# A change to a kernel

A Trainium2 kernel in raw Bass for eight cores. Each change is traced through the code before it is run; then its result is given, and at the end why.

## The inputs

From the reference program:

~~~python
kernel_name = 'mk_seq_preln_d1_jaxref_1024_656095'
def setup_inputs(seed: int = 0):
    np.random.seed(seed)
    _w = jnp.asarray
    def _L0_attn_setup():
        import jax, jax.numpy as jnp
        import numpy as np
        B, S, D = (4, 2048, 1024)
        KD, VD = (1024, 1024)
        key = jax.random.key(seed)
        ks = jax.random.split(key, 9)
        sc_in = 1.0 / np.sqrt(D)
        sc_v = 1.0 / np.sqrt(VD)
        return {'x': jax.random.normal(ks[0], (B, S, D), dtype=jnp.float32), 'Wq': jax.random.normal(ks[1], (KD, D), dtype=jnp.float32) * sc_in, 'bq': jax.random.normal(ks[2], (KD,), dtype=jnp.float32) * 0.01, 'Wk': jax.random.normal(ks[3], (KD, D), dtype=jnp.float32) * sc_in, 'bk': jax.random.normal(ks[4], (KD,), dtype=jnp.float32) * 0.01, 'Wv': jax.random.normal(ks[5], (VD, D), dtype=jnp.float32) * sc_in, 'bv': jax.random.normal(ks[6], (VD,), dtype=jnp.float32) * 0.01, 'Wo': jax.random.normal(ks[7], (D, VD), dtype=jnp.float32) * sc_v, 'bo': jax.random.normal(ks[8], (D,), dtype=jnp.float32) * 0.01}
    _L0_attn_in = _L0_attn_setup()
    def _L0_ffn_setup():
        import jax, jax.numpy as jnp
        import numpy as np
        DIM = 1024
        def _reference_tuple_inner(x, W_r, W_k, W_v, mu_r, mu_k):
            B, T, C = x.shape
            x_prev = jnp.concatenate([jnp.zeros((B, 1, C), x.dtype), x[:, :-1, :]], axis=1)
            xr = mu_r * x + (1.0 - mu_r) * x_prev
            xk = mu_k * x + (1.0 - mu_k) * x_prev
            r = jax.nn.sigmoid(jnp.einsum('btc,dc->btd', xr, W_r))
            k = jnp.einsum('btc,dc->btd', xk, W_k)
            k_act = jnp.square(jax.nn.relu(k))
            out = r * jnp.einsum('btc,dc->btd', k_act, W_v)
            new_state = x[:, -1, :]
            return (out, new_state)
        key = jax.random.key(seed)
        ks = jax.random.split(key, 6)
        B, T, C = (8, 2048, DIM)
        x = jax.random.normal(ks[0], (B, T, C), dtype=jnp.float32)
        s = 1.0 / np.sqrt(C)
        W_r = jax.random.uniform(ks[1], (C, C), jnp.float32, -s, s)
        W_k = jax.random.uniform(ks[2], (C, C), jnp.float32, -s, s)
        W_v = jax.random.uniform(ks[3], (C, C), jnp.float32, -s, s)
        mu_r = jax.random.uniform(ks[4], (C,), jnp.float32)
        mu_k = jax.random.uniform(ks[5], (C,), jnp.float32)
        return {'x': x, 'W_r': W_r, 'W_k': W_k, 'W_v': W_v, 'mu_r': mu_r, 'mu_k': mu_k}
    _L0_ffn_in = _L0_ffn_setup()
    _d = {
        "L0_attn_x": _L0_attn_in["x"],
        "L0_attn_Wq": _L0_attn_in["Wq"],
        "L0_attn_bq": _L0_attn_in["bq"],
        "L0_attn_Wk": _L0_attn_in["Wk"],
        "L0_attn_bk": _L0_attn_in["bk"],
        "L0_attn_Wv": _L0_attn_in["Wv"],
        "L0_attn_bv": _L0_attn_in["bv"],
        "L0_attn_Wo": _L0_attn_in["Wo"],
        "L0_attn_bo": _L0_attn_in["bo"],
        "L0_ffn_W_r": _L0_ffn_in["W_r"],
        "L0_ffn_W_k": _L0_ffn_in["W_k"],
        "L0_ffn_W_v": _L0_ffn_in["W_v"],
        "L0_ffn_mu_r": _L0_ffn_in["mu_r"],
        "L0_ffn_mu_k": _L0_ffn_in["mu_k"],
    }
    _x0 = _d["L0_attn_x"]
    _d["L0_attn_x"] = jax.random.normal(jax.random.fold_in(jax.random.key(seed), 1), (8, 4096, 1024), dtype=_x0.dtype)
    del _x0
    return _d
~~~

## The kernel

This version passes the check below. Parts that the changes do not touch are left out, as marked.

~~~python
import numpy as np
import ml_dtypes
import concourse.bass as bass
import concourse.mybir as mybir
from concourse.bass_utils import run_bass_kernel_spmd
F32 = mybir.dt.float32
BF16 = mybir.dt.bfloat16
AF = mybir.ActivationFunctionType
OP = mybir.AluOpType
AX = mybir.AxisListType
D = 1024
NCH = 8
class Region:
    def __init__(self, nc, base, top):
        self.nc = nc
        self.cur = base
        self.top = top
    def t(self, name, shape, dtype):
        per_part = int(np.prod(shape[1:])) * mybir.dt.size(dtype)
        addr = (self.cur + 63) & ~63
        self.cur = addr + per_part
        assert self.cur <= self.top, (
            f"SBUF overflow: {name} ends at {self.cur} > {self.top}")
        return self.nc.alloc_sbuf_tensor_at(name, shape, dtype, offset=addr)
def build_core(S):
    nc = bass.Bass("TRN2", target_bir_lowering=False)
    NU = S // 512
    NBLK = S // 128
    QG = 1024
    NG = S // QG
    SUBS = QG // 128
    TUC = 256
    NU2 = S // TUC
    assert S % QG == 0
    xd = nc.dram_tensor("x", [S, D], F32, kind="ExternalInput")
    wd = {w: nc.dram_tensor(w + "t", [D, D], F32, kind="ExternalInput")
          for w in ("wq", "wk", "wv", "wo", "wr", "wk2", "wv2")}
    bqf = nc.dram_tensor("bqf", [128, 8], F32, kind="ExternalInput")
    bkf = nc.dram_tensor("bkf", [128, 8], F32, kind="ExternalInput")
    bof = nc.dram_tensor("bof", [128, 8], F32, kind="ExternalInput")
    murf = nc.dram_tensor("murf", [128, 8], F32, kind="ExternalInput")
    mukf = nc.dram_tensor("mukf", [128, 8], F32, kind="ExternalInput")
    bvbd = nc.dram_tensor("bvb", [128, D], F32, kind="ExternalInput")
    idbd = nc.dram_tensor("idb", [128, 128], BF16, kind="ExternalInput")
    idfd = nc.dram_tensor("idf", [128, 128], F32, kind="ExternalInput")
    maskd = nc.dram_tensor("mask", [128, 128], F32, kind="ExternalInput")
    epsd = nc.dram_tensor("epsc", [128, 1], F32, kind="ExternalInput")
    yd = nc.dram_tensor("y", [S, D], F32, kind="ExternalOutput")
    sqh = nc.dram_tensor("sqh", [NCH, 128, S], BF16, kind="Internal")
    sql = nc.dram_tensor("sql", [NCH, 128, S], BF16, kind="Internal")
    skh = nc.dram_tensor("skh", [NCH, 128, S], BF16, kind="Internal")
    skl = nc.dram_tensor("skl", [NCH, 128, S], BF16, kind="Internal")
    svh = nc.dram_tensor("svh", [NBLK, 128, D], BF16, kind="Internal")
    svl = nc.dram_tensor("svl", [NBLK, 128, D], BF16, kind="Internal")
    sx1 = nc.dram_tensor("sx1", [NBLK, 128, D], F32, kind="Internal")
    xr3 = xd.ap().rearrange("(n p) m -> n p m", p=128)
    yr3 = yd.ap().rearrange("(n p) m -> n p m", p=128)
    ps_a = nc.alloc_psum_tensor("ps_a", [128, 512], F32)
    ps_b = nc.alloc_psum_tensor("ps_b", [128, 512], F32)
    ps_c = nc.alloc_psum_tensor("ps_c", [128, 1024], F32)
    ps_d = nc.alloc_psum_tensor("ps_d", [128, 1024], F32)
    ps_t1 = nc.alloc_psum_tensor("ps_t1", [128, 1024], BF16)
    ps_t2 = nc.alloc_psum_tensor("ps_t2", [128, 1024], BF16)
# ... lines 64 to 68 left out
    c_idb = nc.alloc_sbuf_tensor("c_idb", [128, 128], BF16)
    c_idf = nc.alloc_sbuf_tensor("c_idf", [128, 128], F32)
    c_mask = nc.alloc_sbuf_tensor("c_mask", [128, 128], F32)
    c_bq = nc.alloc_sbuf_tensor("c_bq", [128, 8], F32)
    c_bk = nc.alloc_sbuf_tensor("c_bk", [128, 8], F32)
    c_bo = nc.alloc_sbuf_tensor("c_bo", [128, 8], F32)
    c_mur = nc.alloc_sbuf_tensor("c_mur", [128, 8], F32)
    c_muk = nc.alloc_sbuf_tensor("c_muk", [128, 8], F32)
    c_bv = nc.alloc_sbuf_tensor("c_bv", [128, D], F32)
    c_eps = nc.alloc_sbuf_tensor("c_eps", [128, 1], F32)
# ... lines 79 to 81 left out
    NCONST = 16 * len(consts)
# ... lines 83 to 126 left out
    a_sb = [rb.t(f"a_sb{i}", [128, 512], F32) for i in range(4)]
    p_sb = [rb.t(f"p_sb{i}", [128, 512], F32) for i in range(2)]
    phi = [rb.t(f"phi{i}", [128, 512], BF16) for i in range(2)]
    plo = [rb.t(f"plo{i}", [128, 512], BF16) for i in range(2)]
    phiT = [rb.t(f"phiT{i}", [128, 512], BF16) for i in range(2)]
    ploT = [rb.t(f"ploT{i}", [128, 512], BF16) for i in range(2)]
# ... lines 133 to 205 left out
    b_p = sem_of("b_p")
    b_phi = sem_of("b_phi")
    b_plo = sem_of("b_plo")
    b_t1 = sem_of("b_t1")
    b_t2 = sem_of("b_t2")
    b_e1 = sem_of("b_e1")
    b_e2 = sem_of("b_e2")
# ... lines 213 to 252 left out
    items = []
    first_item = []
    for g in range(NG):
        first_item.append(len(items))
        for j in range(2 * (g + 1)):
            for s in range(max(0, 4 * j - 8 * g), SUBS):
                qi = g * SUBS + s
                n_k = min(512, (qi + 1) * 128 - j * 512)
                diag = (qi + 1) * 128 - j * 512 <= 512
                items.append((g, j, s, n_k, j == 0, diag))
    first_item.append(len(items))
    chunks = [(g, j) for g in range(NG) for j in range(2 * (g + 1))]
    chunk_no = {gj: n for n, gj in enumerate(chunks)}
# ... lines 266 to 270 left out
    def wsl(t, ki, mo):
        return t.ap()[:, ki * 1024 + mo * 128: ki * 1024 + (mo + 1) * 128]
    def half(t, ki, h):
        return t.ap()[:, ki * 1024 + h * 512: ki * 1024 + (h + 1) * 512]
    def ysl(t, ki):
        return t.ap()[:, ki * 512:(ki + 1) * 512]
    def ysl256(t, ki):
        return t.ap()[:, ki * 256:(ki + 1) * 256]
    def c512(t, k):
        return t.ap()[:, k * 512:(k + 1) * 512]
    def c1024(t, k):
        return t.ap()[:, k * 1024:(k + 1) * 1024]
    wA_names = ("wq", "wk", "wv")
    wC_names = ("wr", "wk2", "wv2")
    def w_rows(name, ki):
        return wd[name].ap().rearrange("(c p) m -> c p m", p=128)[ki]
    YSPLIT = 640
# ... lines 288 to 290 left out
        def load_x(u):
            if u >= 2:
                e.wait_ge(a_tp, 8 * (u - 1))
            for b in range(4):
                e.dma_start(out=c1024(xa[u % 2], b),
                            in_=xr3[u * 4 + b]).then_inc(x_ld[u % 2], 16)
# ... lines 297 to 312 left out
        def load_q(g):
            if g > 0:
                e.wait_ge(o_t, 16 * g)
            for c in range(NCH):
                e.dma_start(out=c1024(qhiT, c),
                            in_=sqh.ap()[c][:, g * QG:(g + 1) * QG]
                            ).then_inc(q_ld, 16)
                e.dma_start(out=c1024(qloT, c),
                            in_=sql.ap()[c][:, g * QG:(g + 1) * QG]
                            ).then_inc(q_ld, 16)
# ... lines 323 to 362 left out
        def load_w(n):
            if n >= 2:
                e.wait_ge(wc_hi, n - 1)
                e.wait_ge(wc_lo, n - 1)
            e.dma_start(out=stgD[n % 2].ap(),
                        in_=w_rows(wC_names[n // 8], n % 8)
                        ).then_inc(wc_ld[n % 2], 16)
        def load_x1(u):
            if u >= 1:
                e.wait_ge(f_y, u)
            for b in range(2):
                e.dma_start(out=c1024(xin, b), in_=sx1.ap()[u * 2 + b]
                            ).then_inc(xin_ld, 16)
            if u >= 2:
                e.wait_ge(y_st[u % 2], 32 * (u // 2))
            for b in range(2):
                e.dma_start(out=c1024(x1c[u % 2], b), in_=sx1.ap()[u * 2 + b]
                            ).then_inc(x1_ld[u % 2], 16)
# ... lines 381 to 390 left out
    def mm24(e, out, w_hi, w_lo, x_hi, x_lo, wf, xf):
        for k in range(NCH):
            e.matmul(out, wf(w_hi, k), xf(x_hi, k), start=(k == 0),
                     stop=False)
            e.matmul(out, wf(w_hi, k), xf(x_lo, k), start=False, stop=False)
            m = e.matmul(out, wf(w_lo, k), xf(x_hi, k), start=False,
                         stop=(k == NCH - 1))
        return m
    def tensor_prog(e):
# ... lines 400 to 450 left out
        def qk(i):
            g, j, s, n_k, first, diag = items[i]
            n = chunk_no[(g, j)]
            li = i - first_item[g]
            if li == 0:
                e.wait_ge(q_ld, 256 * (g + 1))
# ... lines 457 to 462 left out
            else:
                e.wait_ge(a_qkf, 16 * NU)
            out = psS[li % 2].ap()[:, 0:n_k]
            for k in range(NCH):
                qh = qhiT.ap()[:, k * 1024 + s * 128:k * 1024 + (s + 1) * 128]
                ql = qloT.ap()[:, k * 1024 + s * 128:k * 1024 + (s + 1) * 128]
                kh = khiT[n % 2].ap()[:, k * 512:k * 512 + n_k]
                kl = kloT[n % 2].ap()[:, k * 512:k * 512 + n_k]
                e.matmul(out, qh, kh, start=(k == 0), stop=False)
                e.matmul(out, qh, kl, start=False, stop=False)
                m = e.matmul(out, ql, kh, start=False, stop=(k == NCH - 1))
            m.then_inc(b_qk, 1)
        def rest(i):
            g, j, s, n_k, first, diag = items[i]
            n = chunk_no[(g, j)]
            li = i - first_item[g]
            p = li % 2
            nkb = n_k // 128
            e.wait_ge(b_phi, i + 1)
            if li > 0:
                e.wait_ge(b_e1, i)
            elif g > 0:
                e.wait_ge(o_te, 16 * g)
            for kb in range(nkb):
                m = e.transpose(psT[0].ap()[:, kb * 128:(kb + 1) * 128],
                                phi[p].ap()[:, kb * 128:(kb + 1) * 128],
                                c_idb.ap())
            m.then_inc(b_t1, 1)
            e.wait_ge(b_plo, i + 1)
            if li > 0:
                e.wait_ge(b_e2, i)
            for kb in range(nkb):
                m = e.transpose(psT[1].ap()[:, kb * 128:(kb + 1) * 128],
                                plo[p].ap()[:, kb * 128:(kb + 1) * 128],
                                c_idb.ap())
            m.then_inc(b_t2, 1)
            e.wait_ge(b_e1, i + 1)
            e.wait_ge(b_e2, i + 1)
# ... lines 501 to 518 left out
        for g in range(NG):
            i0, i1 = first_item[g], first_item[g + 1]
            for i in range(i0, i0 + 3):
                qk(i)
# ... lines 523 to 568 left out
            if c == 0:
                e.wait_ge(f_y, u + 1)
            t = nt[0]
            nt[0] += 1
            if t >= 2:
                tp_free(t - 2)
            else:
                e.wait_ge(o_e4, 16 * NG)
            for b in range(2):
                m = e.transpose(
                    psS[t % 2].ap()[:, b * 128:(b + 1) * 128],
                    y2c[u % 2].ap()[:, b * 1024 + c * 128:
                                    b * 1024 + (c + 1) * 128], c_idf.ap())
            m.then_inc(f_tp, 1)
        def tp_free(t):
            kind, n = tp_kind[t]
            e.wait_ge(f_ev if kind == "y" else f_x1, n + 1)
        def hfree(n):
            if n < 4:
                e.wait_ge(o_at, 16 * NG)
                return
            u, k = divmod(n - 4, 24)
            done = (f_sig, f_relu, f_of)[k // 8]
            e.wait_ge(done, 8 * u + k % 8 + 1)
        for c in range(NCH):
            chunk(0, c)
        for u in range(NU2):
            p = u % 2
            fi = 0
            for st in range(3):
                if u == 0:
                    e.wait_ge(wc_hi, 8 * (st + 1))
                    e.wait_ge(wc_lo, 8 * (st + 1))
                for mo in range(NCH):
                    n = 24 * u + 8 * st + mo
                    hfree(n)
                    out = psH[n % 4][:, 0:256]
                    x_hi = (xr_hi[p], xk_hi[p], k2_hi)[st]
                    x_lo = (xr_lo[p], xk_lo[p], k2_lo)[st]
                    for k in range(NCH):
                        if mo == 0 and st == 0:
                            e.wait_ge(f_hi, 16 * u + 2 * k + 2)
                            e.wait_ge(f_lo, 16 * u + 2 * k + 2)
                        if mo == 0 and st == 2:
                            e.wait_ge(f_kh, 8 * u + k + 1)
                            e.wait_ge(f_kl, 8 * u + k + 1)
                        e.matmul(out, wsl(wC_hi[st], k, mo), ysl256(x_hi, k),
                                 start=(k == 0), stop=False)
                        e.matmul(out, wsl(wC_hi[st], k, mo), ysl256(x_lo, k),
                                 start=False, stop=False)
                        m = e.matmul(out, wsl(wC_lo[st], k, mo),
                                     ysl256(x_hi, k), start=False,
                                     stop=(k == NCH - 1))
                    m.then_inc((f_r, f_k, f_v)[st], 1)
                    if st == 2:
                        e.wait_ge(f_of, 8 * u + mo + 1)
                        t = nt[0]
                        nt[0] += 1
                        tp_free(t - 2)
                        for b in range(2):
                            m = e.transpose(
                                psS[t % 2].ap()[:, b * 128:(b + 1) * 128],
                                of32.ap()[:, b * 128:(b + 1) * 128],
                                c_idf.ap())
                        m.then_inc(f_tb, 1)
                    if fi % 3 == 2 and u + 1 < NU2:
                        chunk(u + 1, fi // 3)
                    fi += 1
    def c_psS(i):
        return psS[i].ap()
    tp_kind = [("y", c) for c in range(8)]
    for u in range(NU2):
        fi = 0
        for st in range(3):
            for mo in range(NCH):
                if st == 2:
                    tp_kind.append(("o", 8 * u + mo))
                if fi % 3 == 2 and u + 1 < NU2:
                    tp_kind.append(("y", 8 * (u + 1) + fi // 3))
                fi += 1
    tp_slot = {kn: t for t, kn in enumerate(tp_kind)}
    def vector_prog(e):
        e.wait_ge(c_ld, NCONST)
        def ln_a(u):
            x = xa[u % 2]
            e.wait_ge(x_ld[u % 2], 64 * (u // 2 + 1))
            for b in range(4):
                for h in range(2):
                    e.bn_stats(bnA.ap()[:, (b * 2 + h) * 6:
                                        (b * 2 + h + 1) * 6],
                               x.ap()[:, b * 1024 + h * 512:
                                      b * 1024 + (h + 1) * 512])
            e.drain()
            for b in range(4):
                e.bn_aggr(mvA.ap()[:, b * 2:(b + 1) * 2],
                          bnA.ap()[:, b * 12:(b + 1) * 12]).then_inc(a_mv, 1)
            e.wait_ge(a_sq, u + 1)
            e.reciprocal(rinvA.ap(), rstA.ap())
            e.drain()
            for b in range(4):
                m = e.tensor_scalar(c1024(x, b), c1024(x, b),
                                    mvA.ap()[:, b * 2:b * 2 + 1],
                                    rinvA.ap()[:, b:b + 1],
                                    op0=OP.subtract, op1=OP.mult)
            m.then_inc(a_y, 1)
        def front_a(u):
            if u > 0:
                e.wait_ge(a_ylo_g, u)
            for c in range(NCH):
                e.wait_ge(a_tp, 8 * u + c + 1)
                e.tensor_copy(c512(yT, c), psS[c % 2].ap()
                              ).then_inc(a_ev, 1)
            e.drain()
            e.tensor_copy(yT_hi.ap(), yT.ap()).then_inc(a_yhi, 1)
            e.drain()
            e.tensor_tensor(yT_lo.ap()[:, YSPLIT:4096],
                            yT.ap()[:, YSPLIT:4096],
                            yT_hi.ap()[:, YSPLIT:4096],
                            op=OP.subtract).then_inc(a_ylo_v, 1)
        def back_a(u):
            for mo in range(16):
                i = 16 * u + mo
                p = i % 2
                if i >= 2:
                    e.wait_ge(a_sth[p], 16 * (i // 2))
                    e.wait_ge(a_stl[p], 16 * (i // 2))
                    e.wait_ge(a_qkl, i - 1)
                e.wait_ge(a_qk, i + 1)
                bias = c_bq if mo < 8 else c_bk
                e.tensor_scalar(qk_f[p].ap(), psS[p].ap(),
                                bias.ap()[:, mo % 8:mo % 8 + 1], None,
                                op0=OP.add).then_inc(a_qkf, 1)
                e.drain()
                e.tensor_copy(qk_h[p].ap(), qk_f[p].ap()).then_inc(a_qkh, 1)
            for b in range(4):
                i = 4 * u + b
                p = i % 2
                if i >= 2:
                    e.wait_ge(a_svh[p], 16 * (i // 2))
                    e.wait_ge(a_svl[p], 16 * (i // 2))
                    e.wait_ge(a_vl, i - 1)
                e.wait_ge(a_v, i + 1)
                e.tensor_tensor(v_f[p].ap(), psO[p].ap(), c_bv.ap(),
                                op=OP.add).then_inc(a_vf, 1)
                e.drain()
                e.tensor_copy(v_h[p].ap(), v_f[p].ap()).then_inc(a_vh, 1)
        ln_a(0)
        front_a(0)
        if NU > 1:
            ln_a(1)
        back_a(0)
        for u in range(1, NU):
            front_a(u)
            if u + 1 < NU:
                ln_a(u + 1)
            back_a(u)
        for n in range(8):
            e.wait_ge(wo_ld[n % 2], 16 * (n // 2 + 1))
            e.tensor_copy(c1024(wo_hi, n), stgC[n % 2].ap()).then_inc(wo_h, 1)
            e.drain()
            e.tensor_tensor(wo_lo.ap()[:, n * 1024 + 512:(n + 1) * 1024],
                            stgC[n % 2].ap()[:, 512:1024],
                            wo_hi.ap()[:, n * 1024 + 512:(n + 1) * 1024],
                            op=OP.subtract).then_inc(wo_v, 1)
        sub_ph = [0] * SUBS
        for i, (g, j, s, n_k, first, diag) in enumerate(items):
            li = i - first_item[g]
            p = li % 2
            a = a_sb[li % 4].ap()
            if li == 0:
                sub_ph = [0] * SUBS
            e.wait_ge(b_abs, i + 1)
            if diag:
                e.tensor_tensor(a[:, n_k - 128:n_k], a[:, n_k - 128:n_k],
                                c_mask.ap(), op=OP.add)
                e.drain()
            c_old = 2 * s + sub_ph[s]
            c_new = 2 * s + 1 - sub_ph[s]
            sub_ph[s] = 1 - sub_ph[s]
            if i > 0:
                e.wait_ge(b_p, i)
            if first:
                e.tensor_reduce(nmr.ap()[:, c_new:c_new + 1], a[:, 0:n_k],
                                axis=AX.X, op=OP.max, negate=True)
                e.drain()
            else:
                e.tensor_scalar(js.ap()[:, 0:n_k], a[:, 0:n_k], -1.0,
                                nmr.ap()[:, c_old:c_old + 1], op0=OP.mult,
                                op1=OP.min,
                                accum_out=nmr.ap()[:, c_new:c_new + 1])
                e.drain()
                e.tensor_tensor(nmnew.ap()[:, 1:2],
                                nmr.ap()[:, c_new:c_new + 1],
                                nmr.ap()[:, c_old:c_old + 1],
                                op=OP.subtract)
            e.tensor_scalar(nm32.ap(), nmr.ap()[:, c_new:c_new + 1], 1.0 / 32,
                            None, op0=OP.mult).then_inc(b_st, 1)
            e.wait_ge(b_p, i + 1)
            e.tensor_copy(phi[p].ap()[:, 0:n_k], p_sb[p].ap()[:, 0:n_k]
                          ).then_inc(b_phi, 1)
            e.wait_ge(b_t1, i + 1)
            e.tensor_copy(phiT[p].ap()[:, 0:n_k], psT[0].ap()[:, 0:n_k]
                          ).then_inc(b_e1, 1)
            e.wait_ge(b_t2, i + 1)
            e.tensor_copy(ploT[p].ap()[:, 0:n_k], psT[1].ap()[:, 0:n_k]
                          ).then_inc(b_e2, 1)
            e.wait_ge(b_pv, i + 1)
            osl = c1024(o_sb, s)
            lsl = lr.ap()[:, s:s + 1]
            if first:
                if li == 0 and g > 0:
                    e.wait_ge(o_mm, 16 * g)
                e.tensor_copy(osl, psO[p].ap()).then_inc(b_o, 1)
                e.tensor_copy(lsl, lpart[p].ap()).then_inc(b_l, 1)
            else:
                e.scalar_tensor_tensor(osl, osl, alph[p].ap(), psO[p].ap(),
                                       op0=OP.mult, op1=OP.add
                                       ).then_inc(b_o, 1)
                e.scalar_tensor_tensor(lsl, lsl, alph[p].ap(), lpart[p].ap(),
                                       op0=OP.mult, op1=OP.add
                                       ).then_inc(b_l, 1)
            if diag:
                e.drain()
                e.reciprocal(linv.ap(), lsl)
                e.drain()
                e.tensor_scalar(osl, osl, linv.ap(), None, op0=OP.mult
                                ).then_inc(b_n, 1)
                e.drain()
            if i + 1 == first_item[g + 1]:
                for t in range(16):
                    c = t % 8
                    if t == 0:
                        e.wait_ge(o_l, 8 * (g + 1))
                        e.wait_ge(o_h, 8 * (g + 1))
                    e.wait_ge(o_t, 16 * g + t + 1)
                    dst = (oTb_hi, oTb_lo)[t // 8]
                    e.tensor_copy(c1024(dst, c), psT[t % 2].ap()
                                  ).then_inc(o_te, 1)
                for t in range(16 * g, 16 * (g + 1)):
                    mo = t % 8
                    e.wait_ge(o_mm, t + 1)
                    if t >= 2:
                        e.wait_ge(o_t4, t - 1)
                    e.tensor_scalar(at_bk[t % 2].ap(), psH[t % 4],
                                    c_bo.ap()[:, mo:mo + 1], None,
                                    op0=OP.add).then_inc(o_at, 1)
                    e.wait_ge(o_t4, t + 1)
                    if t >= 2:
                        e.wait_ge(o_acc[t % 2], 16 * (t // 2))
                    e.tensor_copy(at_bk2[t % 2].ap(), psS[t % 2].ap()
                                  ).then_inc(o_e4, 1)
        e.wait_ge(o_acc[0], 16 * 8 * NG)
        e.wait_ge(o_acc[1], 16 * 8 * NG)
        e.memset(sliv.ap(), 0.0)
        def ln_c(u):
            e.wait_ge(xin_ld, 32 * (u + 1))
            for b in range(2):
                for h in range(2):
                    e.bn_stats(bnD.ap()[:, (b * 2 + h) * 6:
                                        (b * 2 + h + 1) * 6],
                               xin.ap()[:, b * 1024 + h * 512:
                                        b * 1024 + (h + 1) * 512])
            e.drain()
            for b in range(2):
                e.bn_aggr(mvD.ap()[:, b * 2:(b + 1) * 2],
                          bnD.ap()[:, b * 12:(b + 1) * 12]).then_inc(f_mv, 1)
            e.wait_ge(f_sq, u + 1)
            e.reciprocal(rinvD.ap(), rstD.ap())
            e.drain()
            for b in range(2):
                m = e.tensor_scalar(c1024(y2c[u % 2], b), c1024(xin, b),
                                    mvD.ap()[:, b * 2:b * 2 + 1],
                                    rinvD.ap()[:, b:b + 1],
                                    op0=OP.subtract, op1=OP.mult)
            m.then_inc(f_y, 1)
        def chunk(u, c):
            n = 8 * u + c
            yc = y2Tc[c % 2].ap()
            t = tp_slot[("y", n)]
            if c == 0 and u >= 2:
                e.wait_ge(f_k, 8 * (u - 1))
            if n >= 2:
                e.wait_ge(f_lo, 2 * (n - 1))
            e.drain()
            e.tensor_copy(yc[:, 0:1], sliv.ap()[:, c:c + 1])
            e.wait_ge(f_tp, n + 1)
            e.tensor_copy(yc[:, 1:257], psS[t % 2].ap()[:, 0:256]
                          ).then_inc(f_ev, 1)
            e.drain()
            e.tensor_copy(sliv.ap()[:, c:c + 1], yc[:, 256:257])
            e.tensor_tensor(d1c.ap(), yc[:, 1:257], yc[:, 0:256],
                            op=OP.subtract)
            e.drain()
            e.scalar_tensor_tensor(xrf[c % 2].ap(), d1c.ap(),
                                   c_mur.ap()[:, c:c + 1], yc[:, 0:256],
                                   op0=OP.mult, op1=OP.add)
            e.scalar_tensor_tensor(xkf[c % 2].ap(), d1c.ap(),
                                   c_muk.ap()[:, c:c + 1], yc[:, 0:256],
                                   op0=OP.mult, op1=OP.add)
            e.drain()
            e.tensor_copy(ysl256(xr_hi[u % 2], c), xrf[c % 2].ap()
                          ).then_inc(f_hi, 1)
            e.tensor_copy(ysl256(xk_hi[u % 2], c), xkf[c % 2].ap()
                          ).then_inc(f_hi, 1)
        ln_c(0)
        for c in range(NCH):
            chunk(0, c)
        for u in range(NU2):
            p = u % 2
            if u + 1 < NU2:
                ln_c(u + 1)
            fi = 0
            for st in range(3):
                if st == 2:
                    e.wait_ge(x1_ld[p], 32 * (u // 2 + 1))
                for mo in range(NCH):
                    n = 24 * u + 8 * st + mo
                    if st == 1:
                        e.wait_ge(f_t, 8 * u + mo + 1)
                        e.tensor_copy(ysl256(k2_hi, mo), t_sb[mo % 2].ap()
                                      ).then_inc(f_kh, 1)
                    if st == 2:
                        t = tp_slot[("o", 8 * u + mo)]
                        e.wait_ge(f_v, 8 * u + mo + 1)
                        e.wait_ge(f_sig, 8 * u + mo + 1)
                        e.tensor_tensor(of32.ap(), psH[n % 4][:, 0:256],
                                        y2c_r(u, mo), op=OP.mult
                                        ).then_inc(f_of, 1)
                        e.wait_ge(f_tb, 8 * u + mo + 1)
                        xs = bass.AP(x1c[p], mo * 128,
                                     [[2048, 128], [1024, 2], [1, 128]])
                        ps3 = bass.AP(psS[t % 2], 0,
                                      [[512, 128], [128, 2], [1, 128]])
                        e.tensor_tensor(xs, ps3, xs, op=OP.add
                                        ).then_inc(f_x1, 1)
                    if fi % 3 == 2 and u + 1 < NU2:
                        chunk(u + 1, fi // 3)
                    fi += 1
    def y2c_r(u, mo):
        return ysl256(y2c[u % 2], mo)
    def scalar_prog(e):
        e.wait_ge(c_ld, NCONST)
        def sqrt_a(u):
            e.wait_ge(a_mv, 4 * (u + 1))
            if u > 0:
                e.wait_ge(a_y, u)
            e.activation(rstA.ap(), bass.AP(mvA, 1, [[8, 128], [2, 4]]),
                         AF.Sqrt, bias=c_eps.ap()).then_inc(a_sq, 1)
        sqrt_a(0)
        for n in range(24):
            e.wait_ge(wa_ld[n % 3], 16 * (n // 3 + 1))
            e.copy(c1024(wA_hi[n // 8], n % 8), stgA[n % 3].ap()
                   ).then_inc(wa_hi, 1)
        sqrt_a(1)
        for u in range(NU):
            if u >= 1 and u + 1 < NU:
                sqrt_a(u + 1)
            for mo in range(16):
                i = 16 * u + mo
                p = i % 2
                dst_h, dst_l = ((sqh, sql), (skh, skl))[mo // 8]
                cols = slice(u * 512, (u + 1) * 512)
                e.wait_ge(a_qkh, i + 1)
                e.dma_start(out=dst_h.ap()[mo % 8][:, cols], in_=qk_h[p].ap()
                            ).then_inc(a_sth[p], 16)
                e.wait_ge(a_qkl, i + 1)
                e.dma_start(out=dst_l.ap()[mo % 8][:, cols], in_=qk_l[p].ap()
                            ).then_inc(a_stl[p], 16)
            for b in range(4):
                i = 4 * u + b
                p = i % 2
                e.wait_ge(a_vh, i + 1)
                e.dma_start(out=svh.ap()[i], in_=v_h[p].ap()
                            ).then_inc(a_svh[p], 16)
                e.wait_ge(a_vl, i + 1)
                e.dma_start(out=svl.ap()[i], in_=v_l[p].ap()
                            ).then_inc(a_svl[p], 16)
        def abs_of(i):
            g, j, s, n_k, first, diag = items[i]
            li = i - first_item[g]
            e.wait_ge(b_qk, i + 1)
            e.activation(a_sb[li % 4].ap()[:, 0:n_k],
                         psS[li % 2].ap()[:, 0:n_k], AF.Abs
                         ).then_inc(b_abs, 1)
        for p in range(2):
            e.wait_ge(a_svl[p], 16 * 2 * NU)
            e.wait_ge(a_stl[p], 16 * 8 * NU)
            e.wait_ge(a_svh[p], 16 * 2 * NU)
            e.wait_ge(a_sth[p], 16 * 8 * NU)
        for g in range(NG):
            i0, i1 = first_item[g], first_item[g + 1]
            abs_of(i0)
            abs_of(i0 + 1)
            for i in range(i0, i1):
                _, j, s, n_k, first, diag = items[i]
                p = (i - i0) % 2
                if i + 2 < i1:
                    abs_of(i + 2)
                e.wait_ge(b_st, i + 1)
                if i >= 2:
                    e.wait_ge(b_l, i - 1)
                    e.wait_ge(b_plo, i - 1)
                if not first:
                    e.activation(alph[p].ap(), nmnew.ap()[:, 1:2], AF.Exp,
                                 scale=1.0 / 32)
                e.activation(p_sb[p].ap()[:, 0:n_k],
                             a_sb[(i - i0) % 4].ap()[:, 0:n_k], AF.Exp,
                             scale=1.0 / 32, bias=nm32.ap(),
                             accum_out=lpart[p].ap()).then_inc(b_p, 1)
            e.wait_ge(b_n, SUBS * (g + 1))
            e.wait_ge(b_qk, i1)
            for c in range(NCH):
                e.copy(bass.AP(o_hi, c * 128, [[8192, 128], [1024, 8],
                                               [1, 128]]),
                       bass.AP(o_sb, c * 128, [[8192, 128], [1024, 8],
                                               [1, 128]])).then_inc(o_h, 1)
        def sqrt_c(u):
            e.wait_ge(f_mv, 2 * (u + 1))
            if u > 0:
                e.wait_ge(f_y, u)
            e.activation(rstD.ap(), bass.AP(mvD, 1, [[4, 128], [2, 2]]),
                         AF.Sqrt, bias=c_eps.ap()).then_inc(f_sq, 1)
        def w_hi_c(n):
            e.wait_ge(wc_ld[n % 2], 16 * (n // 2 + 1))
            e.copy(c1024(wC_hi[n // 8], n % 8), stgD[n % 2].ap()
                   ).then_inc(wc_hi, 1)
        sqrt_c(0)
        for n in range(16):
            w_hi_c(n)
        for u in range(NU2):
            p = u % 2
            if u + 1 < NU2:
                sqrt_c(u + 1)
            for st in range(2):
                if u == 0 and st == 1:
                    for n in range(16, 24):
                        w_hi_c(n)
                for mo in range(NCH):
                    n = 24 * u + 8 * st + mo
                    ps = psH[n % 4][:, 0:256]
                    k = 8 * u + mo
                    if st == 0:
                        e.wait_ge(f_r, k + 1)
                        e.activation(y2c_r(u, mo), ps, AF.Sigmoid
                                     ).then_inc(f_sig, 1)
                        continue
                    e.wait_ge(f_k, k + 1)
                    if k >= 2:
                        e.wait_ge(f_t, k - 1)
                    e.activation(e_sb[mo % 2].ap(), ps, AF.Relu
                                 ).then_inc(f_relu, 1)
                    e.wait_ge(f_relu, k + 1)
                    if k >= 2:
                        e.wait_ge(f_kh, k - 1)
                        e.wait_ge(f_kl, k - 1)
                    e.activation(t_sb[mo % 2].ap(), e_sb[mo % 2].ap(),
                                 AF.Square).then_inc(f_t, 1)
            e.wait_ge(f_x1, 8 * (u + 1))
            for b in range(2):
                e.dma_start(out=yr3[u * 2 + b], in_=c1024(x1c[p], b)
                            ).then_inc(y_st[p], 16)
    def gpsimd_prog(e):
        e.wait_ge(c_ld, NCONST)
        def w_lo(n):
            w, k = n // 8, n % 8
            e.wait_ge(wa_hi, n + 1)
            e.tensor_tensor(c1024(wA_lo[w], k), stgA[n % 3].ap(),
                            c1024(wA_hi[w], k), op=OP.subtract
                            ).then_inc(wa_lo, 1)
        def y_lo(u):
            e.wait_ge(a_yhi, u + 1)
            e.tensor_tensor(yT_lo.ap()[:, 0:YSPLIT], yT.ap()[:, 0:YSPLIT],
                            yT_hi.ap()[:, 0:YSPLIT], op=OP.subtract
                            ).then_inc(a_ylo_g, 1)
        y_lo(0)
        for n in range(24):
            w_lo(n)
        for u in range(NU):
            if u > 0:
                y_lo(u)
            for mo in range(16):
                i = 16 * u + mo
                p = i % 2
                e.wait_ge(a_qkh, i + 1)
                if i >= 2:
                    e.wait_ge(a_stl[p], 16 * (i // 2))
                e.tensor_tensor(qk_l[p].ap(), qk_f[p].ap(), qk_h[p].ap(),
                                op=OP.subtract).then_inc(a_qkl, 1)
            for b in range(4):
                i = 4 * u + b
                p = i % 2
                e.wait_ge(a_vh, i + 1)
                if i >= 2:
                    e.wait_ge(a_svl[p], 16 * (i // 2))
                e.tensor_tensor(v_l[p].ap(), v_f[p].ap(), v_h[p].ap(),
                                op=OP.subtract).then_inc(a_vl, 1)
        for n in range(8):
            e.wait_ge(wo_h, n + 1)
            e.tensor_tensor(wo_lo.ap()[:, n * 1024:n * 1024 + 512],
                            stgC[n % 2].ap()[:, 0:512],
                            wo_hi.ap()[:, n * 1024:n * 1024 + 512],
                            op=OP.subtract).then_inc(wo_g, 1)
        for i, (g, j, s, n_k, first, diag) in enumerate(items):
            p = (i - first_item[g]) % 2
            e.wait_ge(b_phi, i + 1)
            if i >= 2:
                e.wait_ge(b_t2, i - 1)
            e.tensor_tensor(plo[p].ap()[:, 0:n_k], p_sb[p].ap()[:, 0:n_k],
                            phi[p].ap()[:, 0:n_k], op=OP.subtract
                            ).then_inc(b_plo, 1)
            if i + 1 < first_item[g + 1]:
                continue
            for c in range(NCH):
                e.wait_ge(o_h, 8 * g + c + 1)
                lay = [[8192, 128], [1024, 8], [1, 128]]
                e.tensor_tensor(bass.AP(o_lo, c * 128, lay),
                                bass.AP(o_sb, c * 128, lay),
                                bass.AP(o_hi, c * 128, lay),
                                op=OP.subtract).then_inc(o_l, 1)
            e.wait_ge(base_ld, 128 * (g + 1))
            for h in range(2):
                for mo in range(NCH):
                    t = 16 * g + 8 * h + mo
                    e.wait_ge(o_e4, t + 1)
                    e.dma_start(
                        out=bass.AP(sx1, (g * 8 + h * 4) * 128 * 1024
                                    + mo * 128, [[1024, 128],
                                                 [128 * 1024, 4], [1, 128]]),
                        in_=bass.AP(at_bk2[t % 2], 0,
                                    [[512, 128], [128, 4], [1, 128]]),
                        accum_op=OP.add).then_inc(o_acc[t % 2], 16)
        def w_lo_c(n):
            w, k = n // 8, n % 8
            e.wait_ge(wc_hi, n + 1)
            e.tensor_tensor(c1024(wC_lo[w], k), stgD[n % 2].ap(),
                            c1024(wC_hi[w], k), op=OP.subtract
                            ).then_inc(wc_lo, 1)
        def mix_lo(u, c):
            n = 8 * u + c
            e.wait_ge(f_hi, 2 * n + 2)
            e.tensor_tensor(ysl256(xr_lo[u % 2], c), xrf[c % 2].ap(),
                            ysl256(xr_hi[u % 2], c), op=OP.subtract
                            ).then_inc(f_lo, 1)
            e.tensor_tensor(ysl256(xk_lo[u % 2], c), xkf[c % 2].ap(),
                            ysl256(xk_hi[u % 2], c), op=OP.subtract
                            ).then_inc(f_lo, 1)
        for n in range(8):
            w_lo_c(n)
        for c in range(NCH):
            mix_lo(0, c)
        for n in range(8, 16):
            w_lo_c(n)
        for u in range(NU2):
            fi = 0
            for st in range(3):
                if u == 0 and st == 1:
                    for n in range(16, 24):
                        w_lo_c(n)
                for mo in range(NCH):
                    if st == 1:
                        k = 8 * u + mo
                        e.wait_ge(f_kh, k + 1)
                        if u > 0 and mo == 0:
                            e.wait_ge(f_v, 8 * u)
                        e.tensor_tensor(ysl256(k2_lo, mo), t_sb[mo % 2].ap(),
                                        ysl256(k2_hi, mo), op=OP.subtract
                                        ).then_inc(f_kl, 1)
                    if fi % 3 == 2 and u + 1 < NU2:
                        mix_lo(u + 1, fi // 3)
                    fi += 1
    with nc.Block() as block:
        @block.sync
        def _(eng):
            sync_prog(eng)
        @block.tensor
        def _(eng):
            tensor_prog(eng)
        @block.vector
        def _(eng):
            vector_prog(eng)
        @block.scalar
        def _(eng):
            scalar_prog(eng)
        @block.gpsimd
        def _(eng):
            gpsimd_prog(eng)
    return nc
def _host_prep(inputs, S):
    f32 = np.float32
    w = {}
    w["wqt"] = np.ascontiguousarray(inputs["L0_attn_Wq"].T.astype(f32))
    w["wkt"] = np.ascontiguousarray(inputs["L0_attn_Wk"].T.astype(f32))
    w["wvt"] = np.ascontiguousarray(inputs["L0_attn_Wv"].T.astype(f32))
    w["wot"] = np.ascontiguousarray(inputs["L0_attn_Wo"].T.astype(f32))
    w["wrt"] = np.ascontiguousarray(inputs["L0_ffn_W_r"].T.astype(f32))
    w["wk2t"] = np.ascontiguousarray(inputs["L0_ffn_W_k"].T.astype(f32))
    w["wv2t"] = np.ascontiguousarray(inputs["L0_ffn_W_v"].T.astype(f32))
    def fm(v):
        return np.ascontiguousarray(np.asarray(v, f32).reshape(8, 128).T)
    w["bqf"] = fm(inputs["L0_attn_bq"])
    w["bkf"] = fm(inputs["L0_attn_bk"])
    w["bof"] = fm(inputs["L0_attn_bo"])
    w["murf"] = fm(inputs["L0_ffn_mu_r"])
    w["mukf"] = fm(inputs["L0_ffn_mu_k"])
    w["bvb"] = np.ascontiguousarray(
        np.broadcast_to(np.asarray(inputs["L0_attn_bv"], f32)[None, :],
                        (128, D)))
    w["idb"] = np.eye(128, dtype=ml_dtypes.bfloat16)
    w["epsc"] = np.full((128, 1), 1e-5, f32)
    w["idf"] = np.eye(128, dtype=f32)
    mask = np.zeros((128, 128), f32)
    iu = np.triu_indices(128, 1)
    mask[iu] = -1.0e30
    w["mask"] = mask
    return w
def kernel(**inputs):
    x = np.asarray(inputs["L0_attn_x"], np.float32)
    Bsz, S, _ = x.shape
    assert Bsz == 8
    nc = build_core(S)
    shared = _host_prep(inputs, S)
    in_maps = []
    for b in range(Bsz):
        m = dict(shared)
        m["x"] = np.ascontiguousarray(x[b])
        in_maps.append(m)
    res = run_bass_kernel_spmd(nc, in_maps, core_ids=list(range(8)))
    return np.stack([np.asarray(r["y"], np.float32) for r in res.results],
                    axis=0)
~~~

## The check

Each version is built for the chip and then run in the instruction-level simulator with its race detector on. The run must end, and the outputs must be finite and agree with the reference within bounds. A version can fail by a data race, a semaphore race, a deadlock, NaN or inf, wrong values, a read of memory that it has not written, or a refusal by the build. The simulator fills memory that was never written with NaN and refuses most reads of bytes that still belong to an earlier tile. The race detector takes semaphore waits and drains, with what follows from them, as order. Queue order serves between TensorE's matmuls and transposes, except in the row-tile case below; on another engine it does not order a compute instruction's write after an earlier compute instruction's read, whatever the distance. It also counts as data races, when nothing orders them, two engines on one PSUM bank and 32-partition quadrant, reads included; two matmuls from different row tiles of one tiling mode into one bank and quadrant; and two Pool instructions in which different Q7 cores both read or both write the same 16 partitions, the cores being counted from each operand's start partition. A wait on an engine's compute instruction covers its earlier compute instructions. Most reads of SBUF or PSUM bytes last written under another tensor's name are refused, padding included.

## Change 1, to the kernel above

~~~diff
--- before.py
+++ after.py
@@ -766,6 +766,12 @@
             e.wait_ge(b_p, i + 1)
             e.tensor_copy(phi[p].ap()[:, 0:n_k], p_sb[p].ap()[:, 0:n_k]
                           ).then_inc(b_phi, 1)
+            if i >= 2:
+                e.wait_ge(b_t2, i - 1)
+            e.drain()
+            e.tensor_tensor(plo[p].ap()[:, 0:n_k], p_sb[p].ap()[:, 0:n_k],
+                            phi[p].ap()[:, 0:n_k], op=OP.subtract
+                            ).then_inc(b_plo, 1)
             e.wait_ge(b_t1, i + 1)
             e.tensor_copy(phiT[p].ap()[:, 0:n_k], psT[0].ap()[:, 0:n_k]
                           ).then_inc(b_e1, 1)
@@ -1069,13 +1075,6 @@
                             wo_hi.ap()[:, n * 1024:n * 1024 + 512],
                             op=OP.subtract).then_inc(wo_g, 1)
         for i, (g, j, s, n_k, first, diag) in enumerate(items):
-            p = (i - first_item[g]) % 2
-            e.wait_ge(b_phi, i + 1)
-            if i >= 2:
-                e.wait_ge(b_t2, i - 1)
-            e.tensor_tensor(plo[p].ap()[:, 0:n_k], p_sb[p].ap()[:, 0:n_k],
-                            phi[p].ap()[:, 0:n_k], op=OP.subtract
-                            ).then_inc(b_plo, 1)
             if i + 1 < first_item[g + 1]:
                 continue
             for c in range(NCH):
~~~

### Trace

1. The diff, hunk by hunk.
 - Vector hunk, item loop: after the `phi[p]` copy it adds a wait on `b_t2`, `e.drain()`, and a subtract that reads `p_sb[p]` and `phi[p]`, writes `plo[p]` and increments `b_plo`.
 - Pool hunk, item loop: it removes `p`, the waits on `b_phi` and `b_t2`, and the same subtract. The once-per-group tail stays.

2. Loop sizes. S = 4096 gives NG = 4. Group 0 has 8 + 4 = 12 items, then 28, 44 and 60, for 144 in all. Every count is even, so slot parity `li % 2` equals `i % 2` across group borders, and "two items back" is always the same slot.

3. Is the new operand set ready and legal? `p_sb[p]` comes from ScalarE, and `e.wait_ge(b_p, i + 1)` stands before both Vector reads. `phi[p]` is written by the preceding Vector copy. The Trainium skill's VectorE page warns that queue order does not make a same-engine read after write safe; here the added `e.drain()` stands between copy and subtract. All three operands are SBUF, start at partition 0 and have width n_k ≤ 512; the output is bf16. `yT_lo` is formed on Vector in the same way with fp32 and bf16 inputs. No PSUM is touched, and both inputs start in the same quadrant.

4. Can the `plo[p]` write overtake TensorE's earlier read? Item 0 uses slot 0 and item 1 slot 1, with no wait needed for a previous item. Item 2 waits `b_t2` ≥ 1, which is item 0's last plo transpose. Item 12, the first of group 1, waits for 11, meaning items 0..10 have transposed; item 10 was slot 0. Item 143 waits for 142, which covers item 141. The wait precedes the write, so this read is ordered; so is the older write of the same slot, since TensorE waited for its `b_plo`.

5. A new hazard: Vector now reads `phi[p]` at item i and overwrites it at i + 2. Does anything beyond queue order separate them? Within item i, TensorE's second transposes wait `b_plo` ≥ i + 1 and end in `b_t2`; Vector then executes `e.wait_ge(b_t2, i + 1)` before its ploT copy. For i = 0 that is `b_plo` 1, `b_t2` 1, then item 2's phi copy. The semaphore chain closes it, and item i + 1's drain does too. TensorE's own phi reads are covered by `b_t1`.

6. Could ScalarE overwrite `p_sb[p]` while the moved subtract reads it? At i = 2 ScalarE waits `b_plo` ≥ 1, which is now Vector's item 0 subtract; at i = 143 it waits for 142. The increment is attached to the subtract, so the read is complete.

7. Does the move create a cycle? For item 0 Vector signals `b_phi` 1, drains, signals `b_plo` 1, then waits `b_t1` 1. TensorE needs `b_phi` 1 for the first transposes and `b_plo` 1 for the second. At item 2 the new wait for `b_t2` 1 is already met: item 1 required 2. No dependency points back to a later Vector instruction. In the printed code `b_plo` has one incrementing engine and still ends at 144, so the waits keep their meaning.

8. What did Pool lose with its waits? Its next work is `o_lo`, behind `e.wait_ge(o_h, 8 * g + c + 1)`. ScalarE signals `o_h` only after `b_n` reaches 8(g + 1) and `b_qk` reaches i1, so `o_sb` is final. Old `o_lo` readers from group g - 1 are finished: Pool waited `o_e4` through 16g, whose chain follows those transposes. The DMA tail keeps `base_ld` and `o_e4`.

9. Phase borders. The region definitions are left out, so possible aliases cannot be listed. Vector's first plo write follows `b_abs` 1, and ScalarE reaches that only after waiting for the final `a_svl`, `a_stl`, `a_svh` and `a_sth` counts, which cover Pool's phase-A work. At the far end, `o_e4` is incremented by Vector after its last subtract, and Pool's accumulating DMAs wait for it; Vector waits for both `o_acc` totals before phase C. sync_prog and load_kv are partly left out; the `b_plo` count they could see is unchanged.

10. Weighing. Arithmetic and counts are the same, and the same-engine read after write is drained. The riskiest new access is Vector's read of freshly written `phi[p]`, closed by `e.drain()`; next is its overwrite two items later, closed by `e.wait_ge(b_t2, i + 1)`. No fault follows from the printed lines, so the forecast is a pass, with remaining doubt in the hidden regions.

Verdict before the run: it passes the check (chance of passing: 94 in 100).

### Result

The version passed the check. It also gave the right result on a Trainium2 chip.

## Why change 1 passed

A near version failed with a data race:

~~~text
RaceCondition: Single-core race (core 0)
READ(phi0_103) without proper synchronization with prior op WRITE(phi0_103) which is DVE instruction #556, but this READ is only synchronized with DVE instructions through #555.
Prior Instruction I-30180 : DVE TensorCopy out=[dt.bfloat16@phi0_103_set:[[512, 128], [1, 128]]] in=[dt.float32@p_sb0_101_set:[[512, 128], [1, 128]]]  update:S[b_phi]++1
Current Instruction I-30181 : DVE TensorTensor out=[dt.bfloat16@plo0_105_set:[[512, 128], [1, 128]]] in=[dt.float32@p_sb0_101_set:[[512, 128], [1, 128]], dt.bfloat16@phi0_103_set:[[512, 128], [1, 128]]] op=AluOpType.subtract  update:S[b_plo]++1
~~~

From that version to this one:

~~~diff
--- before.py
+++ after.py
@@ -769,4 +769,5 @@
             if i >= 2:
                 e.wait_ge(b_t2, i - 1)
+            e.drain()
             e.tensor_tensor(plo[p].ap()[:, 0:n_k], p_sb[p].ap()[:, 0:n_k],
                             phi[p].ap()[:, 0:n_k], op=OP.subtract
~~~

The weakest place is the moved subtract's read of `phi[p]`, which the `tensor_copy` just before it writes on the same engine. On Pool this read stood behind `e.wait_ge(b_phi, i + 1)`; the move drops that wait. What replaces it is `e.drain()` between copy and subtract.

The near version differs by that one line. Its message names the pair: the `TensorCopy` that writes `phi0_103` and increments `b_phi` (I-30180, DVE #556), and the `TensorTensor` that reads it into `plo0_105` (I-30181), synchronized only through #555. The added `e.wait_ge(b_t2, i - 1)` concerns TensorE's earlier transposes of `plo`, so it cannot order this copy.

The deciding rule is in the message and on the Trainium skill's VectorE page: queue order alone does not make a same-engine read after write safe; that page measured stale reads on trn2. The simulator and chip runs of the drained version both passed; no chip run of the near version is shown.

The other new orders hold too: `b_t2` guards the rewriting of `plo[p]`, and ScalarE's `e.wait_ge(b_plo, i - 1)` guards the rewriting of `p_sb[p]`.

The trace in hindsight. The forecast was right. Step 3 decided it: it named the same-engine read after write and closed it with the added `e.drain()`, which the near version's race confirms.

Recounted: 12 + 28 + 44 + 60 = 144 items; item 12 waits for 11, item 143 for 142. Step 7's "item 1 required 2" is Vector's wait on `b_t2` before item 1's `ploT` copy, and it is right. 

Step 9 rested partly on left-out region definitions; the pass settles that doubt for this build.

To carry over. When an operation moves onto the Vector engine that produces its input, check that a drain or a completion wait replaces the cross-engine wait it left behind, and that waits for older readers of the slot are not mistaken for it.
